# A change to a kernel

A Trainium2 kernel in Tile for eight cores. Each change is traced through the code before it is run; then its result is given, and at the end why.

## The inputs

From the reference program:

~~~python
kernel_name = 'mk_seq_postln_d1_jaxref_r4_e3fa3f'
~~~

The reference program's inputs, by name, type and shape, before any split over the cores:

~~~text
L0_attn_x: bfloat16 [4, 1024, 256]
L0_attn_w_wave: bfloat16 [256, 24]
L0_attn_b_wave: bfloat16 [24]
L0_attn_w_query: bfloat16 [256, 128]
L0_attn_b_query: bfloat16 [128]
L0_attn_key_weight: bfloat16 [16]
L0_attn_w_se1: bfloat16 [256, 64]
L0_attn_b_se1: bfloat16 [64]
L0_attn_w_se2: bfloat16 [64, 256]
L0_attn_b_se2: bfloat16 [256]
L0_attn_w_out: bfloat16 [256, 256]
L0_ffn_ln1_w: bfloat16 [256]
L0_ffn_ln1_b: bfloat16 [256]
L0_ffn_w_qkv: bfloat16 [256, 768]
L0_ffn_w_proj: bfloat16 [256, 256]
L0_ffn_ln2_w: bfloat16 [256]
L0_ffn_ln2_b: bfloat16 [256]
L0_ffn_gate_w: bfloat16 [256, 8]
L0_ffn_gate_b: bfloat16 [8]
L0_ffn_w1: bfloat16 [8, 256, 1024]
L0_ffn_w2: bfloat16 [8, 1024, 256]
~~~

## The kernel

This version passes the check below. Parts that the changes do not touch are left out, as marked.

~~~python
from contextlib import ExitStack
import numpy as np
import ml_dtypes
from concourse import bass, mybir
from concourse.libnrt import (
    PhysicalAddress,
    get_dma_mask_from_physical,
    logical_to_physical_core_id,
)
F32 = mybir.dt.float32
BF = mybir.dt.bfloat16
F16 = mybir.dt.float16
I16 = mybir.dt.int16
I32 = mybir.dt.int32
ALU = mybir.AluOpType
ACTF = mybir.ActivationFunctionType
AX = mybir.AxisListType
ET = mybir.EngineType
ALL = [list(range(8))]
MAGIC = 12582912.0
KBIG = float(2.0**100)
SHIFT = -35.0
NX = 7
NS = (8 + NX) * 64
NCH = (NS + 127) // 128
def input_shard_spec():
    return {"L0_attn_x": (("core_a", "core_b"), None, None)}
def send_to(tc, cc, sem, dst_rank, out_for, src):
    for arm in tc.SwitchCoreId([ET.Pool], n=256):
        me = arm.logical % 8
        to = dst_rank(me)
# ... lines 32 to 34 left out
        pa = PhysicalAddress.from_phys(phys)
# ... lines 36 to 45 left out
        )
def pair_engines():
    n = {
        bin(
            get_dma_mask_from_physical(
                logical_to_physical_core_id(r, 0, trn_type="TRN2"),
                logical_to_physical_core_id(r ^ 1, 0, trn_type="TRN2"),
            )
        ).count("1")
        for r in range(128)
    }
    assert len(n) == 1, n
    return n.pop()
def gather_arms(tc, cc, sem, every, src):
    for arm in tc.SwitchCoreId([ET.Pool], n=256):
        me = arm.logical % 8
        first = logical_to_physical_core_id(arm.logical - me, arm.node_id_4, trn_type="TRN2")
# ... lines 63 to 74 left out
        else:
            n = 0
            for r in range(1, 8):
                phys = logical_to_physical_core_id(arm.logical + r, arm.node_id_4, trn_type="TRN2")
                n += bin(get_dma_mask_from_physical(phys, first)).count("1")
            cc.wait_inc(sem, n, acquire=[every[:]])
def kernel(tc, ins, outs):
    nc = tc.nc
    V, S, P, T, SP = nc.vector, nc.scalar, nc.gpsimd, nc.tensor, nc.sync
    out = outs[0]
    A = {k: v[tuple(slice(None) for _ in v.shape)] for k, v in ins.items()}
# ... lines 86 to 97 left out
    sg = np.arange(-16, 17).astype(np.float32)
    slot_of = lambda p: (p % 64) // 16
    e8 = np.arange(8, dtype=np.float32)
    def rep(a):
        return np.broadcast_to(np.asarray(a, np.float32).reshape(1, -1), (128, np.asarray(a).size))
# ... lines 103 to 124 left out
    NCF = cf_np.shape[2]
# ... lines 126 to 134 left out
        np.concatenate([np.eye(128), np.ones((128, 128)), rep(np.arange(NS))], 1).astype(np.float16), name="chtab"
# ... lines 136 to 139 left out
    with ExitStack() as st:
        cp = st.enter_context(tc.tile_pool(name="const", bufs=1))
        sb = st.enter_context(tc.tile_pool(name="sb", bufs=1))
        wk = st.enter_context(tc.tile_pool(name="wk", bufs=2))
        stq, sta, stb = ExitStack(), ExitStack(), ExitStack()
        pb = stb.enter_context(tc.tile_pool(name="pb", bufs=1, side="right"))
        pq = stq.enter_context(tc.tile_pool(name="pq", bufs=1, side="right"))
        pa = sta.enter_context(tc.tile_pool(name="pa", bufs=1))
        pp = st.enter_context(tc.tile_pool(name="pp", bufs=1, space=bass.MemoryType.PSUM))
        def ps(tag, dt=F32):
            w = (1024 if tag == "big" else 512) * (1 if dt == F32 else 2)
            return pp.tile([128, w], dt, name=tag, tag=tag, bufs=2)
        def ld(shape, dt, src, name, eng=None):
            t = cp.tile(shape, dt, name=name)
            (eng or SP).dma_start(out=t[:], in_=src)
            return t
        xw = pa.tile([128, 7, 256], BF, name="xw")
        def ldx(lb, eng):
            row = half * (128 * (7 - 2 * lb)) + 128 * lb
            eng.dma_start(out=xw[:, lb, :], in_=x[0, bass.ds(row, 128), :])
        dum = cp.tile([128, 1], F32, name="dum")
# ... lines 161 to 163 left out
        wwq = cp.tile([128, 2, 152], BF, name="wwq")
        S.dma_start(out=wwq[:, :, 0:24], in_=A["L0_attn_w_wave"].rearrange("(k p) n -> p k n", p=128))
# ... lines 166 to 168 left out
        bwq = cp.tile([1, 152], BF, name="bwq")
        S.dma_start(out=bwq[:, 0:24], in_=A["L0_attn_b_wave"].unsqueeze(0))
        S.dma_start(out=bwq[:, 24:152], in_=A["L0_attn_b_query"].unsqueeze(0))
        for lb in range(4):
            ldx(lb, SP)
        kwb = cp.tile([128, 16], BF, name="kwb")
        S.dma_start(out=kwb[:], in_=A["L0_attn_key_weight"].unsqueeze(0).partition_broadcast(128))
        cf = cp.tile([128, NCF], F32, name="cf")
        SP.dma_start(out=cf[:], in_=cf_d[bass.ds(half, 1), :, :].rearrange("a p k -> p (a k)"))
        jc = pa.tile([128, 896], F32, name="jc")
        SP.dma_start(out=jc[:], in_=jt_d[bass.ds(half, 1), :].broadcast_to([128, 896]))
# ... lines 180 to 183 left out
        C = lambda n: cf[:, cols[n]]
        tcol, id32, eps = cf[:, 0:4], C("id32"), C("eps")
# ... lines 186 to 190 left out
        vecs = cp.tile([128, 2, 8], BF, name="vecs")
# ... lines 192 to 196 left out
        ones1 = cp.tile([1, 128], BF, name="ones1")
        V.memset(ones1[:], 1.0)
        xaug = pa.tile([128, 7, 8, 33], BF, name="xaug")
        P.memset(xaug[:, :, :, 32:33], 1.0)
        wqk = cp.tile([128, 2, 2, 2, 128], BF, name="wqk")
        for lb in range(7):
            P.tensor_copy(xaug[:, lb, :, 0:32], xw[:, lb, :].rearrange("p (h d) -> p h d", h=8))
        xT = pa.tile([128, 2, 512], BF, name="xT")
        hsb = pa.tile([128, 4, 152], F32, name="hsb")
        for kk in range(4):
            pt = ps("small", BF)
# ... lines 208 to 210 left out
            pj = ps("acc")
            for c in range(2):
                T.matmul(pj[:, 0:152], lhsT=xT[:, c, kk * 128 : kk * 128 + 128], rhs=wwq[:, c, :], start=(c == 0), stop=False)
            T.matmul(pj[:, 0:152], lhsT=ones1[:], rhs=bwq[:], start=False, stop=True)
            S.copy(hsb[:, kk, :], pj[:, 0:152])
        th0 = pa.tile([128, 4, 152], F32, name="th0")
        S.activation(th0[:], hsb[:], ACTF.Tanh, scale=0.5)
        u = pa.tile([128, 4, 152], F32, name="u")
        V.scalar_tensor_tensor(u[:], th0[:], 1.0, hsb[:], ALU.add, ALU.mult)
        tw = pa.tile([128, 4, 24], F32, name="tw")
        S.activation(tw[:], u[:, :, 0:24], ACTF.Tanh, scale=0.25)
        S.activation(tw[:, :, 8:16], u[:, :, 8:16], ACTF.Tanh, scale=0.5)
        uq = pa.tile([128, 32, 16], F32, name="uq")
        V.tensor_tensor(
# ... lines 225 to 229 left out
        qk2 = sb.tile([128, 4, 8], F32, name="qk2")
        V.tensor_reduce(qk2[:].rearrange("p k h -> p (k h)"), uq[:], AX.X, ALU.add)
        r3 = sb.tile([128, 4, 3], F32, name="r3")
        V.tensor_reduce(r3[:].rearrange("p k g -> p (k g)"), tw[:].rearrange("p k (g h) -> p (k g) h", g=3), AX.X, ALU.add)
        sc = sb.tile([128, 12, 4], F32, name="sc")
# ... lines 235 to 245 left out
        def b8(ap):
            return ap.unsqueeze(2).broadcast_to([128, 4, 8])
        b0 = sb.tile([128, 4, 8], F32, name="b0")
        V.tensor_tensor(b0[:], qk2[:], b8(fb), ALU.mult)
        abf = sb.tile([128, 4, 8], F16, name="abf")
        V.scalar_tensor_tensor(abf[:], b0[:], -1e-12, b8(fd), ALU.add, ALU.subtract)
        pos = pa.tile([128, 4, 33], F32, name="pos")
        def b33(ap):
            return ap.unsqueeze(2).broadcast_to([128, 4, 33])
# ... lines 255 to 258 left out
        va = pa.tile([128, 4, 33], F32, name="va")
        vd = pa.tile([128, 4, 33], F32, name="vd")
# ... lines 261 to 263 left out
        nmin = sb.tile([128, 4], F32, name="nmin")
        V.tensor_reduce(nmin[:], va[:], AX.X, ALU.min)
        nneg = sb.tile([128, 4], F32, name="nneg")
        V.tensor_scalar(nneg[:], nmin[:], -1.0, -100.0, ALU.mult, ALU.add)
        tn = sb.tile([128, 4, 8], F32, name="tn")
        V.tensor_tensor(tn[:], abf[:], b8(nneg[:]), ALU.mult)
        mbf = sb.tile([128, 4, 8], F16, name="mbf")
        V.scalar_tensor_tensor(mbf[:], abf[:], -16.0, tn[:], ALU.mult, ALU.min)
        def plain_denominators():
            bb = sb.tile([128, 4, 8], F32, name="bb")
            P.tensor_tensor(bb[:], abf[:], b8(fd), ALU.add)
            zz = pa.tile([128, 32, 33], F32, name="zz")
            zp = sb.tile([128, 4, 8], F32, name="zp")
            V.tensor_tensor(
                zz[:],
                bb[:].rearrange("p k h -> p (k h)").unsqueeze(2).broadcast_to([128, 32, 33]),
                C("asg").unsqueeze(1).broadcast_to([128, 32, 33]),
                ALU.mult,
            )
            V.tensor_tensor(zz[:], zz[:], mbf[:].rearrange("p k h -> p (k h)").unsqueeze(2).broadcast_to([128, 32, 33]), ALU.add)
            zmx = zz
            S.activation(zmx[:], zz[:], ACTF.Exp)
            V.tensor_tensor(
                zz[:].rearrange("p (k h) s -> p k h s", k=4),
                zmx[:].rearrange("p (k h) s -> p k h s", k=4),
                vd[:].unsqueeze(2).broadcast_to([128, 4, 8, 33]),
                ALU.mult,
            )
            V.tensor_reduce(zp[:].rearrange("p k h -> p (k h)"), zz[:], AX.X, ALU.add)
            return zp
        vecf = cp.tile([128, 2, 8], F32, name="vecf")
        P.tensor_copy(vecf[:, :, 0:5], vecs[:, :, 0:5])
        hb2 = cp.tile([128, 2], F32, name="hb2")
        P.tensor_scalar(hb2[:], vecf[:, :, 0], 0.5, 0.0, ALU.mult, ALU.add)
        b1f = cp.tile([64, 2], F32, name="b1f")
        P.tensor_copy(b1f[:, 0:1], bse1[:])
        P.tensor_scalar(b1f[:, 1:2], bse1[:], 0.5, 0.0, ALU.mult, ALU.add)
        gw = cp.tile([128, 2, 8], F32, name="gw")
        gb1 = cp.tile([1, 8], F32, name="gb1")
        on1f = cp.tile([1, 128], F32, name="on1f")
        x1 = sb.tile([128, 4, 256], F32, name="x1")
        xn_own = sb.tile([128, 2, 2, 2, 256], BF, name="xn_own")
        xn_rem = sb.tile([128, 2, 2, 2, 256], BF, name="xn_rem")
        vaug = sb.tile([128, 8, 16, 17], F16, name="vaug")
        qs = pq.tile([128, 2, 2, 8, 256], BF, name="qs")
        ks = pq.tile([128, 4, 8, 256], BF, name="ks")
        P.memset(qs[:].rearrange("p a b c d -> p (a b c d)").bitcast(F32), 0.0)
        for hp in range(2):
# ... lines 312 to 320 left out
        cc1 = pair_cc.enter_context(tc.collective(replica_groups=ALL, shared_outs=[xn_rem[:]], sems=3))
        passed = cc1.remote_sem_update_broadcast(cc1.sems[2]).ins
        SPLIT = [(i, c) for i in range(2) for c in range(2)]
        def proj_qk(src, pr, side, qk, hi_eng):
            pj = ps("small")
            for ck in range(2):
                for n, (i, c) in enumerate(SPLIT):
                    T.matmul(
                        pj[:, ck * 256 : ck * 256 + 256],
                        lhsT=wqk[:, c, qk, ck, :],
                        rhs=src[:, i, c, :],
                        start=(n == 0),
                        stop=(n == 3),
                    )
            hl = wk.tile([128, 2, 512], BF, name="hl", bufs=4)
            (S.copy if hi_eng is S else V.tensor_copy)(hl[:, 0, :], pj[:, 0:512])
            V.tensor_tensor(hl[:, 1, :], pj[:, 0:512], hl[:, 0, :], ALU.subtract)
            for slot, part in enumerate((0, 0, 1) if qk else (0, 1, 0)):
                for hp in range(2):
                    rows = slice(64 * hp + 16 * slot, 64 * hp + 16 * slot + 16)
                    if qk:
                        dst = ks[rows, side * 2 + pr, :, :].rearrange("d (g c) t -> d g (c t)", c=2)
                    else:
                        dst = qs[rows, pr, hp, :, :].rearrange("d (g c) t -> d g (c t)", c=2)
                    SP.dma_start(out=dst, in_=hl[64 * hp : 64 * hp + 64, part, :])
        def proj_v(src, pr, side, hi_eng):
            jbs = slice(side * 4 + 2 * pr, side * 4 + 2 * pr + 2)
            pv = ps("small")
            for j in range(2):
                for n, (i, c) in enumerate(SPLIT):
                    T.matmul(
                        pv[:, j * 256 : j * 256 + 256],
                        lhsT=src[:, i, c, j * 128 : j * 128 + 128],
                        rhs=wqkv[:, c, 512:768],
                        start=(j == 0 and n == 0),
                        stop=(j == 1 and n == 3),
                        skip_group_check=True,
                    )
            pvv = pv[:, 0:512].rearrange("p (j h d) -> p j h d", j=2, h=16)
            (S.copy if hi_eng is S else V.tensor_copy)(vaug[:, jbs, :, 0:16], pvv)
        def prep(kk):
            W = 128 * (4 + kk)
            mid = pa.tile([128, 896], F32, name="mid", bufs=2)
            S.activation(mid[:, :W], jc[:, :W], ACTF.Identity, scale=finv[:, kk : kk + 1], bias=nb[:, kk : kk + 1])
            s0 = pa.tile([128, 896], BF, name="s0", bufs=2)
# ... lines 366 to 368 left out
            n0 = pa.tile([128, 896], BF, name="n0", bufs=1)
            V.tensor_scalar(n0[:, :W].bitcast(I16), s0[:, :W].bitcast(I16), 0x7FFF, None, ALU.bitwise_and)
            V.tensor_scalar(mid[:, :W].bitcast(I32), mid[:, :W].bitcast(I32), 0x7FFFFFFF, None, ALU.bitwise_and)
            miss = pa.tile([128, 896], BF, name="miss", bufs=1)
            V.tensor_scalar(miss[:, :W], mid[:, :W], hf2[:, kk : kk + 1], 15.5 * KBIG, ALU.is_gt, ALU.mult)
            nK = pa.tile([128, 896], BF, name="nK", bufs=2)
            V.tensor_tensor(nK[:, :W], miss[:, :W], n0[:, :W], ALU.add)
            oK = pa.tile([128, 896], BF, name="oK", bufs=2)
            on_k = V.tensor_scalar(oK[:, :W], miss[:, :W], 1.0 / 15.5, 1.0, ALU.mult, ALU.add)
            i2b = i2.unsqueeze(1).broadcast_to([128, 8, 64])
            Da = pa.tile([128, 8, 64], F16, name="Da", bufs=2)
            (V if kk == 0 else P).tensor_tensor(Da[:], i2b, abf[:, kk, :].unsqueeze(2).broadcast_to([128, 8, 64]), ALU.mult)
            Dm = pa.tile([128, 8, 64], F16, name="Dm", bufs=2)
            P.tensor_tensor(Dm[:], i2b, mbf[:, kk, :].unsqueeze(2).broadcast_to([128, 8, 64]), ALU.mult)
            return nK, oK, Da, Dm, on_k.ins
        def attend(kk, nK, oK, Da, Dm, _):
            acc = ps("acc")
            nblk = 4 + kk
            for jb in range(nblk):
                zps = ps("big")
                jsl = slice(jb * 128, jb * 128 + 128)
                for lh, rh, first in ((nK, Da, True), (oK, Dm, False)):
                    for v in range(2):
                        r = slice(64 * v, 64 * v + 64)
                        T.matmul(
                            zps[:, v * 512 : v * 512 + 512],
                            lhsT=lh[r, jsl],
                            rhs=rh[r].rearrange("p h t -> p (h t)"),
                            start=first,
                            stop=not first,
                        )
                E = pa.tile([128, 8, 128], F16, name="E", bufs=3)
                S.activation(
                    E[:].rearrange("p h (v t) -> p v h t", v=2),
                    zps[:].rearrange("p (v h t) -> p v h t", v=2, h=8),
                    ACTF.Exp,
                )
                for h in range(8):
                    T.matmul(
                        acc[:, h * 33 : h * 33 + 33],
                        lhsT=E[:, h, :],
                        rhs=xaug[:, jb, h, :],
                        start=(jb == 0 and h == 0),
                        stop=(jb == nblk - 1 and h == 7),
                        skip_group_check=True,
                    )
            return acc
        def finish(k0, accs, zp):
            nj = len(accs)
            F = 128 * nj
            nm = f"_{nj}"
            den = wk.tile([128, nj, 8], F32, name="den" + nm)
            on = pa.tile([128, nj, 256], F16, name="on" + nm, bufs=2)
# ... lines 422 to 432 left out
            pt = ps("small", F16)
# ... lines 434 to 437 left out
            oT = pa.tile([128, 2, F], F16, name="oT" + nm, bufs=2)
            V.tensor_copy(oT[:], pt[:, 0 : 2 * F].rearrange("p (c t) -> p c t", c=2))
            yield
            p1 = ps("small")
            for c in range(2):
                T.matmul(p1[0:64, 0:F], lhsT=wse1[:, c, :], rhs=oT[:, c, :], start=(c == 0), stop=(c == 1))
            t1 = pa.tile([64, F], F32, name="t1" + nm, bufs=2)
            S.activation(t1[:], p1[0:64, 0:F], ACTF.Tanh, scale=0.5, bias=b1f[:, 1:2])
            h1 = pa.tile([64, F], F32, name="h1" + nm, bufs=2)
            V.tensor_scalar(h1[:], p1[0:64, 0:F], b1f[:, 0:1], None, ALU.add)
            s1 = pa.tile([64, F], F16, name="s1" + nm, bufs=2)
            V.scalar_tensor_tensor(s1[:], t1[:], 1.0, h1[:], ALU.add, ALU.mult)
            yield
            p2 = ps("small")
            for c in range(2):
                T.matmul(p2[:, c * F : c * F + F], lhsT=wse2[:, c * 128 : c * 128 + 128], rhs=s1[:], start=True, stop=True)
            t2 = pa.tile([128, 2, F], F32, name="t2" + nm, bufs=2)
            o2 = pa.tile([128, 2, F], F16, name="o2" + nm, bufs=2)
# ... lines 456 to 459 left out
            p3 = ps("small")
# ... lines 461 to 469 left out
            t3 = pa.tile([128, nj, 256], F32, name="t3" + nm, bufs=2)
            S.activation(t3[:].rearrange("p j n -> p (j n)"), p3[:, 0 : 256 * nj], ACTF.Tanh, scale=0.25)
            g3 = pa.tile([128, nj, 256], F32, name="g3" + nm, bufs=2)
            V.scalar_tensor_tensor(g3[:], t3[:], 1.0, p3[:, 0 : 256 * nj].rearrange("p (j n) -> p j n", j=nj), ALU.add, ALU.mult)
            mv = wk.tile([128, nj, 2], F32, name="mvp" + nm)
            for j in range(nj):
                V.scalar_tensor_tensor(g3[:, j, :], g3[:, j, :], 0.25, xw[:, k0 + j, :], ALU.mult, ALU.add)
                st6 = wk.tile([128, 6], F32, name="st6")
                V.bn_stats(st6[:], g3[:, j, :])
                V.bn_aggr(mv[:, j, :], st6[:])
            rs = wk.tile([128, 4, nj], F32, name="rsp" + nm)
            V.tensor_scalar(rs[:, 0, :], mv[:, :, 1], 1.0 + 1e-5, 1e-10, ALU.mult, ALU.add)
            V.tensor_scalar(rs[:, 1, :], mv[:, :, 1], 1e-5, None, ALU.add)
            P.tensor_tensor(rs[:, 2, :], rs[:, 0, :], eps[:, 0:nj], ALU.pow)
            P.tensor_tensor(rs[:, 3, :], rs[:, 1, :], eps[:, 0:nj], ALU.pow)
            xh = wk.tile([128, nj, 256], F32, name="xhp" + nm)
            for j in range(nj):
                V.tensor_scalar(xh[:, j, :], g3[:, j, :], mv[:, j, 0:1], rs[:, 2, j : j + 1], ALU.subtract, ALU.mult)
            for j in range(nj):
                P.tensor_scalar(x1[:, k0 + j, :], g3[:, j, :], mv[:, j, 0:1], rs[:, 3, j : j + 1], ALU.subtract, ALU.mult)
            yield
            pt2 = ps("small")
# ... lines 492 to 495 left out
            xf = wk.tile([128, 2, F], F32, name="xfp" + nm)
# ... lines 497 to 499 left out
            for c in range(2):
                V.tensor_copy(xn_own[:, pr, 0, c, tl], xf[:, c, :])
                V.tensor_tensor(xn_own[:, pr, 1, c, tl], xf[:, c, :], xn_own[:, pr, 0, c, tl], ALU.subtract)
        def run(g):
            for _ in g:
                pass
        def send_piece(p):
            send_to(tc, cc1, cc1.sems[p], lambda me: me ^ 1, lambda me: xn_rem[:, p].rearrange("p i c t -> p (i c t)"), xn_own[:, p].rearrange("p i c t -> p (i c t)"))
        pr = prep(0)
        acc0 = attend(0, *pr)
        pr = prep(1)
        acc1 = attend(1, *pr)
# ... lines 512 to 514 left out
        pr2 = prep(2)
        pr3 = prep(3)
        for c in range(2):
            for qk in range(2):
                wv = wqkv[:, c, qk * 256 : qk * 256 + 256].rearrange("p (g k h d) -> p k h d g", g=4, k=2, h=2)
                for ck in range(2):
                    for hp in range(2):
                        P.tensor_copy(
                            wqk[:, c, qk, ck, hp * 64 : hp * 64 + 64].rearrange("p (d g) -> p d g", g=4), wv[:, ck, hp, :, :]
                        )
        run(finish(0, (acc0, acc1), zp))
        send_piece(0)
        proj_qk(xn_own[:, 0], 0, 0, 1, S)
        proj_qk(xn_own[:, 0], 0, 0, 0, S)
        proj_v(xn_own[:, 0], 0, 0, S)
        acc2 = attend(2, *pr2)
        run(finish(2, (acc2,), zp))
        P.tensor_copy(gw[:], gwb[:])
        P.tensor_copy(gb1[:], gbb[:])
        P.memset(on1f[:], 1.0)
        ones32 = cp.tile([128, 128], F32, name="ones32")
        P.memset(ones32[:], 1.0)
        gwf = cp.tile([128, 2, 8], F32, name="gwf")
        gwc = cp.tile([128, 2, 8], F32, name="gwc")
        for c in range(2):
            P.tensor_scalar(gwf[:, c, :], gw[:, c, :], vecf[:, c, 3:4], 0.0, ALU.mult, ALU.add)
            P.tensor_scalar(gwc[:, c, :], gw[:, c, :], vecf[:, c, 4:5], 0.0, ALU.mult, ALU.add)
        pc12 = ps("small")
        for c in range(2):
            T.matmul(pc12[:, 0:8], lhsT=ones32[:], rhs=gwf[:, c, :], start=(c == 0), stop=(c == 1))
        for c in range(2):
            T.matmul(pc12[:, 8:16], lhsT=ones32[:], rhs=gwc[:, c, :], start=(c == 0), stop=False)
        T.matmul(pc12[:, 8:16], lhsT=on1f[:], rhs=gb1[:], start=False, stop=True)
        c12 = cp.tile([128, 16], F32, name="c12")
        V.tensor_copy(c12[:], pc12[:, 0:16])
        acc3 = attend(3, *pr3)
        cc1.wait_inc(cc1.sems[0], pair_engines(), acquire=[xn_rem[:, 0]])
        y16 = sb.tile([128, 4, 256], F16, name="y16")
        s12 = sb.tile([128, 4, 256], F32, name="s12")
        xb2 = sb.tile([128, 4, 256], BF, name="xb2")
        lg = sb.tile([128, 4, 8], F32, name="lg")
        oh = sb.tile([128, 4, 8], BF, name="oh")
        def unit(acc, it, piece, hh, j, first, last):
            jb = 2 * piece + j
            pe = pb.tile([128, 8, 128], BF, name="pe", bufs=3)
            def score():
                sps = ps("big")
                for g4 in range(4):
                    T.matmul(
                        sps[:, g4 * 256 : g4 * 256 + 256],
                        lhsT=ks[:, piece, hh * 4 + g4, j * 128 : j * 128 + 128],
                        rhs=qs[:, it // 2, :, hh * 4 + g4, (it % 2) * 128 : (it % 2) * 128 + 128],
                        start=True,
                        stop=True,
                    )
                S.activation(pe[:].rearrange("p h n -> p (h n)"), sps[:], ACTF.Exp, scale=0.25)
            def values():
                for h8 in range(8):
                    h = hh * 8 + h8
                    T.matmul(
                        acc[:, h * 17 : h * 17 + 17],
                        lhsT=pe[:, h8, :],
                        rhs=vaug[:, jb, h, :],
                        start=(first and h8 == 0),
                        stop=(last and h8 == 7),
                        skip_group_check=True,
                    )
            return score, values
        def units_of(acc, it, pieces, first, last):
            l = [(p, hh, j) for p in pieces for hh in range(2) for j in range(2)]
            return [(acc, it, p, hh, j, first and n == 0, last and n == len(l) - 1) for n, (p, hh, j) in enumerate(l)]
        def normalise(acc, it):
            av = acc[:, 0:272].rearrange("p (h d) -> p h d", h=16)
            rd = wk.tile([128, 16], F32, name="rd")
            V.reciprocal(rd[:], av[:, :, 16])
            V.tensor_tensor(
                y16[:, it, :].rearrange("p (h d) -> p h d", h=16),
                av[:, :, 0:16],
                rd[:].unsqueeze(2).broadcast_to([128, 16, 16]),
                ALU.mult,
            )
        def gate(it):
            pt = ps("small", F16)
            for c in range(2):
                T.transpose(pt[:, c * 128 : c * 128 + 128], y16[:, it, c * 128 : c * 128 + 128], id16)
            yT = wk.tile([128, 2, 128], F16, name="yT")
            V.tensor_copy(yT[:], pt[:, 0:256].rearrange("p (c t) -> p c t", c=2))
            yield
            p4 = ps("small")
            for c in range(2):
                T.matmul(p4[:, 0:256], lhsT=yT[:, c, :], rhs=wproj[:, c, :], start=(c == 0), stop=(c == 1))
            x2 = wk.tile([128, 256], F32, name="x2")
            V.tensor_tensor(x2[:], p4[:, 0:256], x1[:, it, :], ALU.add)
            yield
            pt2 = ps("small")
            for c in range(2):
                T.matmul(pt2[:, c * 128 : c * 128 + 128], lhsT=x2[:, c * 128 : c * 128 + 128], rhs=id32, start=True, stop=True)
            st6 = wk.tile([128, 6], F32, name="st6")
            V.bn_stats(st6[:], x2[:])
            mv = wk.tile([128, 2], F32, name="mv")
            V.bn_aggr(mv[:], st6[:])
            rs = wk.tile([128, 4], F32, name="rs")
            V.tensor_scalar(rs[:, 0:1], mv[:, 1:2], 1e-5, None, ALU.add)
            P.tensor_tensor(rs[:, 1:2], rs[:, 0:1], eps[:, 0:1], ALU.pow)
            xf = wk.tile([128, 2, 128], F32, name="xf")
# ... lines 620 to 624 left out
            pl = ps("small")
            for c in range(2):
                T.matmul(pl[:, 0:8], lhsT=xf[:, c, :], rhs=gwf[:, c, :], start=(c == 0), stop=(c == 1))
            lt = wk.tile([128, 8], F32, name="lt")
            V.scalar_tensor_tensor(lt[:], c12[:, 0:8], rs[:, 2:3], pl[:, 0:8], ALU.mult, ALU.add)
            V.scalar_tensor_tensor(lg[:, it, :], lt[:], rs[:, 1:2], c12[:, 8:16], ALU.mult, ALU.add)
            mx = wk.tile([128, 2], F32, name="mx")
            V.tensor_reduce(mx[:, 0:1], lg[:, it, :], AX.X, ALU.max)
            key = wk.tile([128, 8], F32, name="key")
            V.scalar_tensor_tensor(key[:], lg[:, it, :], mx[:, 0:1], C("tie"), ALU.is_equal, ALU.mult)
            V.tensor_reduce(mx[:, 1:2], key[:], AX.X, ALU.max)
            V.tensor_scalar(oh[:, it, :], key[:], mx[:, 1:2], None, ALU.is_equal)
        w12 = []
        def late_loads():
            cc1.wait_inc(cc1.sems[2], passed.remote_sem_inc(), acquire=[xn_rem[:]])
            pair_cc.close()
            sta.close()
            pw = st.enter_context(tc.tile_pool(name="pw", bufs=1))
            w1t = pw.tile([128, 8 * 2 * 1024], BF, name="w1t")
            w2t = pw.tile([128, 8 * 8 * 256], BF, name="w2t")
            w12.extend((w1t, w2t))
            for e in range(8):
                SP.dma_start(
                    out=w1t[:, e * 2048 : (e + 1) * 2048].rearrange("p (k n) -> p k n", k=2),
                    in_=A["L0_ffn_w1"][e].rearrange("(k p) n -> p k n", p=128),
                )
                SP.dma_start(
                    out=w2t[:, e * 2048 : (e + 1) * 2048].rearrange("p (k n) -> p k n", k=8),
                    in_=A["L0_ffn_w2"][e].rearrange("(k p) n -> p k n", p=128),
                )
        def last_k():
            cc1.wait_inc(cc1.sems[1], pair_engines(), acquire=[xn_rem[:, 1]])
            proj_qk(xn_rem[:, 1], 1, 1, 1, V)
        def mark(g, after=None):
            def step():
                if next(g, 0) == 0 and after:
                    after()
            return step
        class Pipe:
            def __init__(self):
                self.behind, self.n = [], 0
            def go(self, units, at):
                for n, u in enumerate(units):
                    score, values = unit(*u)
                    score()
                    self.behind.append(values)
                    if len(self.behind) > 2:
                        self.behind.pop(0)()
                    for f in at.get(n, ()):
                        f()
            def flush(self):
                while self.behind:
                    self.behind.pop(0)()
        with tc.manual_schedule(engines={ET.PE}):
            f3 = finish(3, (acc3,), zp)
            next(f3)
            accs = [None, None]
            proj_qk(xn_rem[:, 0], 0, 1, 1, V)
            f3s = mark(f3, lambda: send_piece(1))
            proj_v(xn_rem[:, 0], 0, 1, V)
            f3s()
            accs = [ps("acc"), ps("acc")]
            pipe = Pipe()
            l = [u for n, p in enumerate((0, 2)) for it in range(2) for u in units_of(accs[it], it, (p,), n == 0, False)]
            pipe.go(
                l,
                {
                    0: [f3s],
                    2: [f3s],
                    5: [f3s],
                    11: [f3s],
                    13: [lambda: proj_qk(xn_own[:, 1], 1, 0, 1, S)],
                    14: [lambda: proj_v(xn_own[:, 1], 1, 0, S)],
                },
            )
            l = [u for n, p in enumerate((1, 3)) for it in range(2) for u in units_of(accs[it], it, (p,), False, n == 1)]
            pipe.go(
                l,
                {
                    1: [last_k],
                    2: [lambda: proj_v(xn_rem[:, 1], 1, 1, V)],
                    4: [lambda: proj_qk(xn_own[:, 1], 1, 0, 0, V)],
                    5: [late_loads],
                },
            )
            steps = []
            for it in range(2, 4):
                acc = ps("acc") if it == 3 else None
# ... lines 713 to 717 left out
                    acc = ps("acc")
# ... lines 719 to 731 left out
        w1t, w2t = w12
        stq.close()
        stb.close()
        pc = st.enter_context(tc.tile_pool(name="pc", bufs=1, side="right"))
        every = pc.tile([128, 7, 1024], BF, name="every")
# ... lines 737 to 740 left out
        rk = ps("small")
        for it in range(4):
# ... lines 743 to 747 left out
        cnt = pc.tile([128, 5, 8], F32, name="cnt")
# ... lines 749 to 753 left out
        for sft, dst in ((1, tmp8), (2, tmpb), (4, incl)):
# ... lines 755 to 759 left out
        be8 = pc.tile([128, NX, 8], F32, name="be8")
        V.tensor_tensor(be8[:], C("blk").rearrange("p (b e) -> p b e", e=8), incl.unsqueeze(1).broadcast_to([128, NX, 8]), ALU.is_ge)
        be = pc.tile([128, NX], F32, name="be")
        V.tensor_reduce(be[:], be8[:], AX.X, ALU.add)
        bei = pc.tile([128, NX], I32, name="bei")
        V.tensor_scalar(bei[:], be[:], 7.0, None, ALU.min)
        rkv = rk[:, 0:32].rearrange("p (k e) -> p k e", k=4)
        slo = pc.tile([128, 4, 8], F32, name="slo")
        sl2 = pc.tile([128, 4, 8], F32, name="sl2")
# ... lines 769 to 772 left out
        slot = pc.tile([128, 4], F32, name="slot")
        V.tensor_reduce(slot[:], slo[:], AX.X, ALU.add)
        pm = pc.tile([128, 4, NS], BF, name="pm")
        for it in range(4):
            V.tensor_scalar(pm[:, it, :], slot_i, slot[:, it : it + 1], None, ALU.is_equal)
        sbp = ps("small")
        for it in range(4):
            ds = pc.tile([128, 128], F16, name="ds", bufs=2)
            V.tensor_scalar(ds[:], id16, slot[:, it : it + 1], None, ALU.mult)
            T.matmul(sbp[:, it * 128 : it * 128 + 128], lhsT=ones16, rhs=ds[:], start=True, stop=True)
        slb = pc.tile([128, 512], F16, name="slb")
        slb_on = V.tensor_copy(slb[:], sbp[:]).ins
        def stage(b):
            ev = V.value_load(bei[0:1, b - 8 : b - 7], min_val=0, max_val=7)
            w1x = pc.tile([128, 2048], BF, name="w1x", bufs=4)
            w2x = pc.tile([128, 2048], BF, name="w2x", bufs=4)
            V.tensor_copy(w1x[:], w1t[:, bass.ds(ev * 2048, 2048)])
            V.tensor_copy(w2x[:], w2t[:, bass.ds(ev * 2048, 2048)])
            return w1x, w2x
        xs = pc.tile([128, 2, NS], BF, name="xs")
# ... lines 793 to 795 left out
                pj = ps("acc")
# ... lines 797 to 803 left out
        moe = ps("big")
        for ch2 in range(NCH):
# ... lines 806 to 810 left out
            yt = ps("acc")
            ytv = yt[:, 0:256].rearrange("p (c t) -> p c t", c=2)
            for bi, b in enumerate(blocks):
# ... lines 814 to 818 left out
                hps = ps("small")
# ... lines 820 to 828 left out
                hT = pc.tile([128, 8, 64], BF, name="hT", bufs=3)
# ... lines 830 to 839 left out
            yb = pc.tile([128, 2, 128], BF, name="yb", bufs=2)
            V.tensor_copy(yb[:, :, 0:nt], ytv[:, :, 0:nt])
            ytp = ps("acc", BF)
            for c in range(2):
                T.transpose(ytp[0:nt, c * 128 : c * 128 + 128], yb[:, c, 0:nt], idb)
            ys = pc.tile([128, 256], BF, name="ys", bufs=2)
            V.tensor_copy(ys[0:nt, :], ytp[0:nt, 0:256])
            ptm = pc.tile([128, 512], BF, name="ptm", bufs=2)
# ... lines 848 to 857 left out
        fin = pc.tile([128, 4, 256], BF, name="fin")
        r4 = pc.tile([128, 4, 256], F32, name="r4")
        mv4 = pc.tile([128, 4, 2], F32, name="mv4")
        for it in range(4):
            V.tensor_tensor(r4[:, it, :], moe[:, it * 256 : it * 256 + 256], s12[:, it, :], ALU.add)
            st6 = wk.tile([128, 6], F32, name="st6")
            V.bn_stats(st6[:], r4[:, it, :])
            V.bn_aggr(mv4[:, it, :], st6[:])
        rs4 = pc.tile([128, 3, 4], F32, name="rs4")
# ... lines 867 to 869 left out
        for it in range(4):
# ... lines 871 to 874 left out
        gather_arms(tc, cc2, cc2.sems[0], every, fin[:].rearrange("p k d -> p (k d)"))
        cc2.wait_inc(cc2.sems[1], passed2.remote_sem_inc(), acquire=[every[:]])
        last_cc.close()
        ev4 = every[:].rearrange("p r (k d) -> p r k d", k=4)
        SP.dma_start(out=out[0, 0:512, :].rearrange("(k p) d -> p k d", p=128), in_=fin[:])
        for b in range(1, 4):
            (S if b % 2 else SP).dma_start(out=out[b, 0:512, :].rearrange("(k p) d -> p k d", p=128), in_=ev4[:, 2 * b - 1, :, :])
        for kk in range(4):
# ... lines 883 to 885 left out
~~~

## The check

Each version is built for the chip and then run in the instruction-level simulator with its race detector on. The run must end, and the outputs must be finite and agree with the reference within bounds. A version can fail by a data race, a semaphore race, a deadlock, NaN or inf, wrong values, a read of memory that it has not written, or a refusal by the build. The simulator fills memory that was never written with NaN and refuses most reads of bytes that still belong to an earlier tile. Tile gives a tile its slot at its first write; tiles of one tag take their slots in the order in which the code first writes them, while other ready work may be reordered; a deadlock over slots is found when the kernel is built. The race detector takes semaphore waits and drains, with what follows from them, as order. Queue order serves between TensorE's matmuls and transposes, except in the row-tile case below; on another engine it does not order a compute instruction's write after an earlier compute instruction's read, whatever the distance. It also counts as data races, when nothing orders them, two engines on one PSUM bank and 32-partition quadrant, reads included; two matmuls from different row tiles of one tiling mode into one bank and quadrant; and two Pool instructions in which different Q7 cores both read or both write the same 16 partitions, the cores being counted from each operand's start partition. A wait on an engine's compute instruction covers its earlier compute instructions. Most reads of SBUF or PSUM bytes last written under another tensor's name are refused, padding included.

## Change 1, to the kernel above

~~~diff
--- before.py
+++ after.py
@@ -95,7 +95,7 @@
             jt[hf, lb * 128 : lb * 128 + 128] = g * 128 + p128 + 0.5
             if lb < 4:
                 tt[hf, :, lb] = g * 128 + p128
-    sg = np.arange(-16, 17).astype(np.float32)
+    sg = np.concatenate([np.arange(17), -np.arange(1, 17)]).astype(np.float32)
     slot_of = lambda p: (p % 64) // 16
     e8 = np.arange(8, dtype=np.float32)
     def rep(a):
@@ -214,9 +214,10 @@
             T.matmul(pj[:, 0:152], lhsT=ones1[:], rhs=bwq[:], start=False, stop=True)
             S.copy(hsb[:, kk, :], pj[:, 0:152])
         th0 = pa.tile([128, 4, 152], F32, name="th0")
-        S.activation(th0[:], hsb[:], ACTF.Tanh, scale=0.5)
         u = pa.tile([128, 4, 152], F32, name="u")
-        V.scalar_tensor_tensor(u[:], th0[:], 1.0, hsb[:], ALU.add, ALU.mult)
+        for cs in (slice(0, 24), slice(24, 152)):
+            S.activation(th0[:, :, cs], hsb[:, :, cs], ACTF.Tanh, scale=0.5)
+            V.scalar_tensor_tensor(u[:, :, cs], th0[:, :, cs], 1.0, hsb[:, :, cs], ALU.add, ALU.mult)
         tw = pa.tile([128, 4, 24], F32, name="tw")
         S.activation(tw[:], u[:, :, 0:24], ACTF.Tanh, scale=0.25)
         S.activation(tw[:, :, 8:16], u[:, :, 8:16], ACTF.Tanh, scale=0.5)
@@ -272,23 +273,26 @@
         def plain_denominators():
             bb = sb.tile([128, 4, 8], F32, name="bb")
             P.tensor_tensor(bb[:], abf[:], b8(fd), ALU.add)
-            zz = pa.tile([128, 32, 33], F32, name="zz")
+            nv = pa.tile([128, 4, 17], F32, name="nv")
+            P.tensor_copy(nv[:, :, 0:1], vd[:, :, 0:1])
+            P.tensor_tensor(nv[:, :, 1:17], vd[:, :, 1:17], vd[:, :, 17:33], ALU.add)
+            zz = pa.tile([128, 32, 17], F32, name="zz")
             zp = sb.tile([128, 4, 8], F32, name="zp")
             V.tensor_tensor(
                 zz[:],
-                bb[:].rearrange("p k h -> p (k h)").unsqueeze(2).broadcast_to([128, 32, 33]),
-                C("asg").unsqueeze(1).broadcast_to([128, 32, 33]),
+                bb[:].rearrange("p k h -> p (k h)").unsqueeze(2).broadcast_to([128, 32, 17]),
+                C("sg")[:, 0:17].unsqueeze(1).broadcast_to([128, 32, 17]),
                 ALU.mult,
             )
-            V.tensor_tensor(zz[:], zz[:], mbf[:].rearrange("p k h -> p (k h)").unsqueeze(2).broadcast_to([128, 32, 33]), ALU.add)
-            zmx = zz
-            S.activation(zmx[:], zz[:], ACTF.Exp)
-            V.tensor_tensor(
-                zz[:].rearrange("p (k h) s -> p k h s", k=4),
-                zmx[:].rearrange("p (k h) s -> p k h s", k=4),
-                vd[:].unsqueeze(2).broadcast_to([128, 4, 8, 33]),
-                ALU.mult,
-            )
+            V.tensor_tensor(zz[:], zz[:], mbf[:].rearrange("p k h -> p (k h)").unsqueeze(2).broadcast_to([128, 32, 17]), ALU.add)
+            S.activation(zz[:], zz[:], ACTF.Exp)
+            for kk in range(4):
+                V.tensor_tensor(
+                    zz[:, kk * 8 : kk * 8 + 8, :],
+                    zz[:, kk * 8 : kk * 8 + 8, :],
+                    nv[:, kk, :].unsqueeze(1).broadcast_to([128, 8, 17]),
+                    ALU.mult,
+                )
             V.tensor_reduce(zp[:].rearrange("p k h -> p (k h)"), zz[:], AX.X, ALU.add)
             return zp
         vecf = cp.tile([128, 2, 8], F32, name="vecf")
@@ -342,7 +346,8 @@
                         dst = ks[rows, side * 2 + pr, :, :].rearrange("d (g c) t -> d g (c t)", c=2)
                     else:
                         dst = qs[rows, pr, hp, :, :].rearrange("d (g c) t -> d g (c t)", c=2)
-                    SP.dma_start(out=dst, in_=hl[64 * hp : 64 * hp + 64, part, :])
+                    last = SP.dma_start(out=dst, in_=hl[64 * hp : 64 * hp + 64, part, :])
+            return last.ins
         def proj_v(src, pr, side, hi_eng):
             jbs = slice(side * 4 + 2 * pr, side * 4 + 2 * pr + 2)
             pv = ps("small")
@@ -381,37 +386,45 @@
             Dm = pa.tile([128, 8, 64], F16, name="Dm", bufs=2)
             P.tensor_tensor(Dm[:], i2b, mbf[:, kk, :].unsqueeze(2).broadcast_to([128, 8, 64]), ALU.mult)
             return nK, oK, Da, Dm, on_k.ins
-        def attend(kk, nK, oK, Da, Dm, _):
+        def attend_units(kk, nK, oK, Da, Dm, _, acc):
+            nblk = 4 + kk
+            def one(jb):
+                E = pa.tile([128, 8, 128], F16, name="E", bufs=4)
+                def score():
+                    zps = ps("big")
+                    jsl = slice(jb * 128, jb * 128 + 128)
+                    for lh, rh, first in ((nK, Da, True), (oK, Dm, False)):
+                        for v in range(2):
+                            r = slice(64 * v, 64 * v + 64)
+                            T.matmul(
+                                zps[:, v * 512 : v * 512 + 512],
+                                lhsT=lh[r, jsl],
+                                rhs=rh[r].rearrange("p h t -> p (h t)"),
+                                start=first,
+                                stop=not first,
+                            )
+                    S.activation(
+                        E[:].rearrange("p h (v t) -> p v h t", v=2),
+                        zps[:].rearrange("p (v h t) -> p v h t", v=2, h=8),
+                        ACTF.Exp,
+                    )
+                def values():
+                    for h in range(8):
+                        T.matmul(
+                            acc[:, h * 33 : h * 33 + 33],
+                            lhsT=E[:, h, :],
+                            rhs=xaug[:, jb, h, :],
+                            start=(jb == 0 and h == 0),
+                            stop=(jb == nblk - 1 and h == 7),
+                            skip_group_check=True,
+                        )
+                return score, values
+            return [one(jb) for jb in range(nblk)]
+        def attend(kk, *pr):
             acc = ps("acc")
-            nblk = 4 + kk
-            for jb in range(nblk):
-                zps = ps("big")
-                jsl = slice(jb * 128, jb * 128 + 128)
-                for lh, rh, first in ((nK, Da, True), (oK, Dm, False)):
-                    for v in range(2):
-                        r = slice(64 * v, 64 * v + 64)
-                        T.matmul(
-                            zps[:, v * 512 : v * 512 + 512],
-                            lhsT=lh[r, jsl],
-                            rhs=rh[r].rearrange("p h t -> p (h t)"),
-                            start=first,
-                            stop=not first,
-                        )
-                E = pa.tile([128, 8, 128], F16, name="E", bufs=3)
-                S.activation(
-                    E[:].rearrange("p h (v t) -> p v h t", v=2),
-                    zps[:].rearrange("p (v h t) -> p v h t", v=2, h=8),
-                    ACTF.Exp,
-                )
-                for h in range(8):
-                    T.matmul(
-                        acc[:, h * 33 : h * 33 + 33],
-                        lhsT=E[:, h, :],
-                        rhs=xaug[:, jb, h, :],
-                        start=(jb == 0 and h == 0),
-                        stop=(jb == nblk - 1 and h == 7),
-                        skip_group_check=True,
-                    )
+            for score, values in attend_units(kk, *pr, acc):
+                score()
+                values()
             return acc
         def finish(k0, accs, zp):
             nj = len(accs)
@@ -480,8 +493,7 @@
             rs = wk.tile([128, 4, nj], F32, name="rsp" + nm)
             V.tensor_scalar(rs[:, 0, :], mv[:, :, 1], 1.0 + 1e-5, 1e-10, ALU.mult, ALU.add)
             V.tensor_scalar(rs[:, 1, :], mv[:, :, 1], 1e-5, None, ALU.add)
-            P.tensor_tensor(rs[:, 2, :], rs[:, 0, :], eps[:, 0:nj], ALU.pow)
-            P.tensor_tensor(rs[:, 3, :], rs[:, 1, :], eps[:, 0:nj], ALU.pow)
+            P.tensor_tensor(rs[:, 2:4, :].rearrange("p a j -> p (a j)"), rs[:, 0:2, :].rearrange("p a j -> p (a j)"), eps[:, 0 : 2 * nj], ALU.pow)
             xh = wk.tile([128, nj, 256], F32, name="xhp" + nm)
             for j in range(nj):
                 V.tensor_scalar(xh[:, j, :], g3[:, j, :], mv[:, j, 0:1], rs[:, 2, j : j + 1], ALU.subtract, ALU.mult)
@@ -522,13 +534,6 @@
                         P.tensor_copy(
                             wqk[:, c, qk, ck, hp * 64 : hp * 64 + 64].rearrange("p (d g) -> p d g", g=4), wv[:, ck, hp, :, :]
                         )
-        run(finish(0, (acc0, acc1), zp))
-        send_piece(0)
-        proj_qk(xn_own[:, 0], 0, 0, 1, S)
-        proj_qk(xn_own[:, 0], 0, 0, 0, S)
-        proj_v(xn_own[:, 0], 0, 0, S)
-        acc2 = attend(2, *pr2)
-        run(finish(2, (acc2,), zp))
         P.tensor_copy(gw[:], gwb[:])
         P.tensor_copy(gb1[:], gbb[:])
         P.memset(on1f[:], 1.0)
@@ -539,16 +544,15 @@
         for c in range(2):
             P.tensor_scalar(gwf[:, c, :], gw[:, c, :], vecf[:, c, 3:4], 0.0, ALU.mult, ALU.add)
             P.tensor_scalar(gwc[:, c, :], gw[:, c, :], vecf[:, c, 4:5], 0.0, ALU.mult, ALU.add)
-        pc12 = ps("small")
-        for c in range(2):
-            T.matmul(pc12[:, 0:8], lhsT=ones32[:], rhs=gwf[:, c, :], start=(c == 0), stop=(c == 1))
-        for c in range(2):
-            T.matmul(pc12[:, 8:16], lhsT=ones32[:], rhs=gwc[:, c, :], start=(c == 0), stop=False)
-        T.matmul(pc12[:, 8:16], lhsT=on1f[:], rhs=gb1[:], start=False, stop=True)
         c12 = cp.tile([128, 16], F32, name="c12")
-        V.tensor_copy(c12[:], pc12[:, 0:16])
-        acc3 = attend(3, *pr3)
-        cc1.wait_inc(cc1.sems[0], pair_engines(), acquire=[xn_rem[:, 0]])
+        def gate_consts():
+            pc12 = ps("small")
+            for c in range(2):
+                T.matmul(pc12[:, 0:8], lhsT=ones32[:], rhs=gwf[:, c, :], start=(c == 0), stop=(c == 1))
+            for c in range(2):
+                T.matmul(pc12[:, 8:16], lhsT=ones32[:], rhs=gwc[:, c, :], start=(c == 0), stop=False)
+            T.matmul(pc12[:, 8:16], lhsT=on1f[:], rhs=gb1[:], start=False, stop=True)
+            V.tensor_copy(c12[:], pc12[:, 0:16])
         y16 = sb.tile([128, 4, 256], F16, name="y16")
         s12 = sb.tile([128, 4, 256], F32, name="s12")
         xb2 = sb.tile([128, 4, 256], BF, name="xb2")
@@ -556,7 +560,7 @@
         oh = sb.tile([128, 4, 8], BF, name="oh")
         def unit(acc, it, piece, hh, j, first, last):
             jb = 2 * piece + j
-            pe = pb.tile([128, 8, 128], BF, name="pe", bufs=3)
+            pe = pb.tile([128, 8, 128], BF, name="pe", bufs=4)
             def score():
                 sps = ps("big")
                 for g4 in range(4):
@@ -582,7 +586,7 @@
             return score, values
         def units_of(acc, it, pieces, first, last):
             l = [(p, hh, j) for p in pieces for hh in range(2) for j in range(2)]
-            return [(acc, it, p, hh, j, first and n == 0, last and n == len(l) - 1) for n, (p, hh, j) in enumerate(l)]
+            return [unit(acc, it, p, hh, j, first and n == 0, last and n == len(l) - 1) for n, (p, hh, j) in enumerate(l)]
         def normalise(acc, it):
             av = acc[:, 0:272].rearrange("p (h d) -> p h d", h=16)
             rd = wk.tile([128, 16], F32, name="rd")
@@ -634,7 +638,7 @@
             V.scalar_tensor_tensor(key[:], lg[:, it, :], mx[:, 0:1], C("tie"), ALU.is_equal, ALU.mult)
             V.tensor_reduce(mx[:, 1:2], key[:], AX.X, ALU.max)
             V.tensor_scalar(oh[:, it, :], key[:], mx[:, 1:2], None, ALU.is_equal)
-        w12 = []
+        w12, last_q = [], []
         def late_loads():
             cc1.wait_inc(cc1.sems[2], passed.remote_sem_inc(), acquire=[xn_rem[:]])
             pair_cc.close()
@@ -643,29 +647,33 @@
             w1t = pw.tile([128, 8 * 2 * 1024], BF, name="w1t")
             w2t = pw.tile([128, 8 * 8 * 256], BF, name="w2t")
             w12.extend((w1t, w2t))
-            for e in range(8):
-                SP.dma_start(
-                    out=w1t[:, e * 2048 : (e + 1) * 2048].rearrange("p (k n) -> p k n", k=2),
-                    in_=A["L0_ffn_w1"][e].rearrange("(k p) n -> p k n", p=128),
-                )
-                SP.dma_start(
-                    out=w2t[:, e * 2048 : (e + 1) * 2048].rearrange("p (k n) -> p k n", k=8),
-                    in_=A["L0_ffn_w2"][e].rearrange("(k p) n -> p k n", p=128),
-                )
+            with tc.issue_after(last_q[0]):
+                for e in range(8):
+                    SP.dma_start(
+                        out=w1t[:, e * 2048 : (e + 1) * 2048].rearrange("p (k n) -> p k n", k=2),
+                        in_=A["L0_ffn_w1"][e].rearrange("(k p) n -> p k n", p=128),
+                    )
+                    SP.dma_start(
+                        out=w2t[:, e * 2048 : (e + 1) * 2048].rearrange("p (k n) -> p k n", k=8),
+                        in_=A["L0_ffn_w2"][e].rearrange("(k p) n -> p k n", p=128),
+                    )
         def last_k():
             cc1.wait_inc(cc1.sems[1], pair_engines(), acquire=[xn_rem[:, 1]])
             proj_qk(xn_rem[:, 1], 1, 1, 1, V)
         def mark(g, after=None):
+            done = []
             def step():
-                if next(g, 0) == 0 and after:
-                    after()
+                if not done and next(g, 0) == 0:
+                    done.append(1)
+                    if after:
+                        after()
             return step
         class Pipe:
             def __init__(self):
                 self.behind, self.n = [], 0
             def go(self, units, at):
                 for n, u in enumerate(units):
-                    score, values = unit(*u)
+                    score, values = u
                     score()
                     self.behind.append(values)
                     if len(self.behind) > 2:
@@ -676,37 +684,51 @@
                 while self.behind:
                     self.behind.pop(0)()
         with tc.manual_schedule(engines={ET.PE}):
+            pipe = Pipe()
+            f01 = finish(0, (acc0, acc1), zp)
+            next(f01)
+            s01 = mark(f01, lambda: send_piece(0))
+            acc2 = ps("acc")
+            pipe.go(attend_units(2, *pr2, acc2), {1: [s01], 2: [s01], 4: [s01]})
+            acc3 = ps("acc")
+            f2 = finish(2, (acc2,), zp)
+            s2 = mark(f2)
+            pipe.go(attend_units(3, *pr3, acc3), {0: [s01], 1: [s2], 3: [s2], 4: [s2], 5: [s01], 6: [s2]})
+            pipe.flush()
             f3 = finish(3, (acc3,), zp)
-            next(f3)
-            accs = [None, None]
+            s3 = mark(f3, lambda: send_piece(1))
+            s3()
+            s2()
+            proj_qk(xn_own[:, 0], 0, 0, 1, S)
+            proj_qk(xn_own[:, 0], 0, 0, 0, S)
+            s3()
+            proj_v(xn_own[:, 0], 0, 0, S)
+            s3()
+            s2()
+            s3()
+            gate_consts()
+            s3()
+            cc1.wait_inc(cc1.sems[0], pair_engines(), acquire=[xn_rem[:, 0]])
             proj_qk(xn_rem[:, 0], 0, 1, 1, V)
-            f3s = mark(f3, lambda: send_piece(1))
             proj_v(xn_rem[:, 0], 0, 1, V)
-            f3s()
+            s2()
+            s3()
+            s3()
             accs = [ps("acc"), ps("acc")]
-            pipe = Pipe()
             l = [u for n, p in enumerate((0, 2)) for it in range(2) for u in units_of(accs[it], it, (p,), n == 0, False)]
             pipe.go(
                 l,
                 {
-                    0: [f3s],
-                    2: [f3s],
-                    5: [f3s],
-                    11: [f3s],
-                    13: [lambda: proj_qk(xn_own[:, 1], 1, 0, 1, S)],
-                    14: [lambda: proj_v(xn_own[:, 1], 1, 0, S)],
+                    1: [lambda: proj_qk(xn_own[:, 1], 1, 0, 1, S)],
+                    2: [lambda: proj_v(xn_own[:, 1], 1, 0, S)],
+                    8: [last_k],
+                    9: [lambda: proj_v(xn_rem[:, 1], 1, 1, V)],
+                    11: [lambda: last_q.append(proj_qk(xn_own[:, 1], 1, 0, 0, V))],
+                    12: [late_loads],
                 },
             )
             l = [u for n, p in enumerate((1, 3)) for it in range(2) for u in units_of(accs[it], it, (p,), False, n == 1)]
-            pipe.go(
-                l,
-                {
-                    1: [last_k],
-                    2: [lambda: proj_v(xn_rem[:, 1], 1, 1, V)],
-                    4: [lambda: proj_qk(xn_own[:, 1], 1, 0, 0, V)],
-                    5: [late_loads],
-                },
-            )
+            pipe.go(l, {})
             steps = []
             for it in range(2, 4):
                 acc = ps("acc") if it == 3 else None
~~~

### Trace

1. The hunks in diff order.
   - `sg`: order changes from -16..16 to 0..16, -1..-16, still 33 values.
   - `th0`/`u`: one activation and one vector op become two each, over columns 0:24 and 24:152.
   - `plain_denominators`: new `nv` [128,4,17] in `pa`; `zz` shrinks from [128,32,33] to [128,32,17]; the table operand changes from `C("asg")` to `C("sg")[:, 0:17]`.
   - `proj_qk` returns its last SP DMA.
   - `attend` is split into `attend_units`; tag `E` goes from 3 to 4 slots.
   - `finish`: two pows become one over `rs[:, 2:4, :]`, with `eps[:, 0 : 2 * nj]`.
   - The runs of finish(0), finish(2), attend(2), attend(3) and the first projections move under the manual PE order; `pc12` moves into `gate_consts`.
   - `pe` goes to 4 slots; `units_of` now returns (score, values) pairs.
   - `late_loads` uses `issue_after`; `mark` gets a `done` guard; the schedule is rewritten, and the wait on `sems[0]` moves.

2. `sg` and the fold. Does slot k pair with slot k+16? Index 1..16 holds +1..+16 and index 17..32 holds -1..-16, so `vd[:, :, 1:17]` and `vd[:, :, 17:33]` pair equal magnitudes, and index 0 stands alone. The old sum was exp(bb·|s|+mbf)·vd over 33 terms; the new one is the same exponent over 17 magnitudes times the summed `vd`. `C("sg")[:, 0:17]` is 0..16, already the magnitude. The lines that fill `pos`, `va`, `vd` and the column table are partly left out; the `min` over `va` does not depend on order. The algebra holds if `vd` is a per-position weight.

3. Operands there. `nv` is written by two Pool instructions over all 17 columns before the four multiplies read it; both Pool instructions start at partition 0, so core k handles the same 16 partitions in each. `nv[:, kk, :].unsqueeze(1)` broadcasts to [128,8,17], matching `zz[:, kk*8:kk*8+8, :]`; kk=0..3 covers 32 rows. All is in SBUF, which Pool may touch. The in-place ops use identical views. Closed.

4. The `u` split. Columns 0:24 and 24:152 cover all 152. `tw` reads 0:24 only, and the query part reads the rest, so no column is left unwritten.

5. The pow. `rs` is [128,4,nj]; rows 2:4 and 0:2 are contiguous, 2·nj elements each. For nj=2 `eps[:, 0:4]` is needed. Is `eps` four wide? Its table entry is left out; the printed uses show widths 1 and 2. `rs4` is [128,3,4], which suggests a four-wide use, but that line is left out. This stays a small open risk. Both input rows are written by the two V ops just above.

6. Number of steps in `finish`. The old code made `next(f3)`, one `f3s()` and calls at 0, 2, 5, 11: six advances. The old `mark` fires `after` on every exhausted call, so the sixth call is the exhausting one if exactly one send is made. Six segments are therefore taken.
   - f01: `next(f01)`, then 1, 2, 4 of attend 2, then 0 and 5 of attend 3: six. `send_piece(0)` fires at unit 5.
   - f2: attend 3 at 1, 3, 4, 6 gives four; the two `s2()` before the wait give six; the seventh is stopped by `if not done`.
   - f3: five `s3()` before the wait, the sixth after `proj_v(xn_rem[:, 0]...)` and its `s2()`, which sends piece 1; the seventh is stopped.
   f2 is finished before f3, so both halves of `xn_own[:, 1]` are written before `send_piece(1)`. Closed.

7. Is `acc2` complete when f2 reads it? Attend 2 has 6 units; Pipe lags by two, so units 4 and 5 are pending after the first `go`. In attend 3, n=0 pops unit 4 and n=1 pops unit 5, and only then does `1: [s2]` run. The accumulation is closed exactly in time. `pipe.flush()` closes `acc3` before `s3()`.

8. Slots of `acc` (2). acc0 and acc1 are held until finish(0) reads them; part of those lines is left out, but `oT` before the first printed yield depends on them through `on`, and `next(f01)` is traced before any write of `acc2`. acc2's first write is at unit 2 of attend 2, acc3's at unit 2 of attend 3. `accs` are first written after f2 and f3 are finished. No slot waits for a later PE instruction.

9. Do six or seven `E` tiles made at once exceed 4 slots? A tile takes its slot at its first write, in `score`. At unit n, only n-2, n-1 and n are live, then n-2 is consumed: three at most. `pe` behaves the same, with 16 made and three live. `big` has 2 slots and each is freed by the Exp, which needs an `E` slot that earlier `values` release; with four slots the PE order never runs ahead of itself.

10. PSUM banks. `big` is 2 slots of 2 banks, `small` and `acc` 2 each: 8 banks. Row tile v=0 writes bank 0 of a `zps` and v=1 bank 1, in either slot. The Trainium skill's PSUM page warns of two row tiles in one bank; the halves still go to different banks. `first_mm` clears a whole bank: `acc` starts only at jb=0, h=0, and nothing else starts in that bank. In `gate_consts` the second start clears the bits of columns 0:8 after that group has ended; data are kept.

11. Three interleaved finishes share `small` and the `_1` tags. f2 and f3 are the only users of `_1` tags, each with 2 slots. A `small` tile's readers are on V or S and depend on PE work already issued, so a third tile waits only on earlier work.

12. Semaphores. The order is send 0, wait `sems[0]`, send 1, wait `sems[1]` (unit 8), wait `sems[2]` (unit 12), as before. Send 0 depends on no wait for the peer's data, so two partners do not wait on each other. The reads of `xn_rem[:, 0]` follow the first wait; those of `xn_rem[:, 1]` at units 8 and 9 follow `last_k`'s wait.

13. First `go` has 2·2·4 = 16 units over pieces 0 and 2. ks piece 0 and vaug 0..1 come from the own projections, piece 2 and vaug 4..5 from the remote ones, all traced earlier. Pieces 1 and 3 are made at units 1, 2, 8, 9, before the second `go`. Query half 1 is made at 11, before it=2.

14. `late_loads` at unit 12: `last_q[0]` was appended at 11, so it exists. `sta.close()` frees `pa`; f01, f2, f3 and all `attend` units are traced before it. The SP weight loads sit behind the last q DMA, and no projection DMA is traced after them.

15. `gb1`, `on1f`, `ones32`, `gwf`, `gwc` are written on Pool before `gate_consts` reads them, and `c12` is written before `gate`. The removed `run(...)` blocks carried no other wait.

16. Space. `pa`: E +2048, `nv` +272, `zz` -2048, net +272; `pb` +2048. The growth is about 2.3 KiB; the total cannot be formed because several tiles are left out.

17. Weighing. The riskiest new access is finish(2) reading `acc2` under the lagged pipe, closed by the pop at n=1 ahead of `1: [s2]`; next are the width of `eps` and the space, both without printed evidence of a fault. No certain failure was found, so a pass is forecast.

Verdict before the run: it passes the check (chance of passing: 80 in 100).

### Result

The version passed the check.

## Why change 1 passed

A near version failed with a data race:

~~~text
concourse.bass_interp.WorkerRaceCondition: Worker process crashed during simulation: 6 (exit code 1), 7 (exit code 1)
Worker 6 raised bass_rust.RaceCondition: Multi-core race on xn_rem_279: prior op issued by core 4, current op issued by core 4 (detected on core 5)
WRITE(xn_rem_279) without proper synchronization with prior op WRITE(xn_rem_279) that updates collective_1_88 to 16, but this WRITE only waited on collective_1_88 >= 0.
[cut]
~~~

From that version to this one:

~~~diff
--- before.py
+++ after.py
@@ -662,7 +662,10 @@
             proj_qk(xn_rem[:, 1], 1, 1, 1, V)
         def mark(g, after=None):
+            done = []
             def step():
-                if next(g, 0) == 0 and after:
-                    after()
+                if not done and next(g, 0) == 0:
+                    done.append(1)
+                    if after:
+                        after()
             return step
         class Pipe:
~~~

The risk is a second send of one piece. The near version's `step()` ran `if next(g, 0) == 0 and after: after()`, so every call on an exhausted generator sends again.

`finish` takes six advances. The earlier kernel made `next(f3)` plus five `f3s` calls; with that `mark`, fewer segments would send twice and more would never send. After the change f01 gets `next(f01)` plus five `s01` calls, which is six. f3 gets seven `s3` calls: five before `cc1.wait_inc(cc1.sems[0]...)`, two after `proj_v(xn_rem[:, 0], 0, 1, V)`. The sixth sends piece 1 and the seventh would send it again.

The near run fits: two writes to `xn_rem`, both issued by core 4, the later one waiting only for `collective_1_88 >= 0`. The message does not name the piece; the counts leave only piece 1, because f01 is never advanced past its sixth step and `mark(f2)` sends nothing. The rule is that two writes to the same bytes of a buffer of the peer need an order; nothing orders a repeated send after the first.

Here `done.append(1)` at exhaustion and `if not done` make the seventh call do nothing, so each piece is sent once. f2's seventh call is harmless either way, because `mark(f2)` has no `after`.

On a chip. No chip run of this version is shown, and a pass in the simulator leaves that open.

The trace in hindsight. Step 6 decided it: it counted six advances, noted that the old `mark` "fires `after` on every exhausted call", and closed f3's seventh call. Step 17 nevertheless ranked the read of `acc2` as riskiest.

One phrase is false: step 11, "Three interleaved finishes share `small` and the `_1` tags". f01 has nj=2 and uses `_2` tags, and it ends at unit 5 of attend 3, before f3 is created, so at most two interleave.

Steps 2, 4, 5 and 8 rested partly on left-out lines. The pass settles, for this check, the weights `vd`, the operand `eps[:, 0 : 2 * nj]`, and the space left open in step 16.

To carry over. When generator steps are redistributed over a schedule, count the calls per generator and check whether an extra call on an exhausted one repeats its completion action, above all a send to another core.
